# A change to a kernel

A Trainium2 kernel in raw Bass. Each change is traced through the code before it is run; then its result is given, and at the end why.

## The inputs

From the reference program:

~~~python
kernel_name = 'mk_adj_preln_d1_adj_r2_351932'
_drawn_inputs = setup_inputs
def setup_inputs(seed: int=0):
    np.random.seed(seed)
    _w = jnp.asarray
    def _rec_inputs():
        import jax
        import jax.numpy as jnp
        _gk = jax.random.key(seed)
        x = 0.0001732 + 1 * jax.random.normal(jax.random.fold_in(_gk, 1), (5120, 64), jnp.float32)
        _w = (1.0 + jnp.arange(5120, dtype=jnp.float32)) ** (-0.5)
        _w = _w / _w.mean()
        _pij = jnp.clip(0.00078125 * _w[:, None] * _w[None, :], 0.0, 1.0)
        _a = jax.random.uniform(jax.random.fold_in(_gk, 2), (5120, 5120)) < _pij
        _af = _a.astype(jnp.float32)
        _af = _af * jax.random.uniform(jax.random.fold_in(_gk, 3), (5120, 5120), jnp.float32, 0.05, 0.02)
        adj = _af
        return (x, adj)
    x, adj = _rec_inputs()
    def _L0_gnn_setup():
        import jax, jax.numpy as jnp
        import numpy as np
        N_USERS = 2048
        N_ITEMS = 3072
        EMB = 64
        LN_EPS = 1e-05
        key = jax.random.key(seed)
        ks = jax.random.split(key, 10)
        N = N_USERS + N_ITEMS
        ego = jax.random.normal(ks[0], (N, EMB), jnp.float32)
        adj = (jax.random.uniform(ks[1], (N, N), jnp.float32) < 0.01).astype(jnp.float32) * 0.02
        xav = float(np.sqrt(6.0 / (EMB + EMB)))
        W_u = jax.random.uniform(ks[2], (EMB, EMB), jnp.float32, -xav, xav)
        W_i = jax.random.uniform(ks[3], (EMB, EMB), jnp.float32, -xav, xav)
        diag_u = jax.random.uniform(ks[4], (N_USERS,), jnp.float32, 0.99, 1.01)
        diag_i = jax.random.uniform(ks[5], (N_ITEMS,), jnp.float32, 0.99, 1.01)
        par_u = jax.random.uniform(ks[6], (2,), jnp.float32, 0.0, 0.99)
        par_i = jax.random.uniform(ks[7], (2,), jnp.float32, 0.0, 0.99)
        ln_gamma = jnp.ones((EMB,), jnp.float32)
        ln_beta = jnp.zeros((EMB,), jnp.float32)
        return {'ego_embeddings': ego, 'adj': adj, 'W_u': W_u, 'diag_u': diag_u, 'par_u': par_u, 'W_i': W_i, 'diag_i': diag_i, 'par_i': par_i, 'ln_gamma': ln_gamma, 'ln_beta': ln_beta}
    _L0_gnn_all = _L0_gnn_setup()
    _L0_gnn_in = {k: v for k, v in _L0_gnn_all.items() if k in ('W_u', 'diag_u', 'par_u', 'W_i', 'diag_i', 'par_i', 'ln_gamma', 'ln_beta')}
    del _L0_gnn_all
    return {'x': x, 'adj': adj, 'L0_gnn_W_u': _L0_gnn_in['W_u'], 'L0_gnn_diag_u': _L0_gnn_in['diag_u'], 'L0_gnn_par_u': _L0_gnn_in['par_u'], 'L0_gnn_W_i': _L0_gnn_in['W_i'], 'L0_gnn_diag_i': _L0_gnn_in['diag_i'], 'L0_gnn_par_i': _L0_gnn_in['par_i'], 'L0_gnn_ln_gamma': _L0_gnn_in['ln_gamma'], 'L0_gnn_ln_beta': _L0_gnn_in['ln_beta']}
def setup_inputs(seed=0):
    import zlib
    import numpy as np
    out = dict(_drawn_inputs(seed))
    spreads = {'L0_gnn_ln_gamma': (1.0, 0.2), 'L0_gnn_ln_beta': (0.0, 0.1)}
    factors = {'L0_gnn_diag_u': 8.0, 'L0_gnn_W_i': 2.924, 'L0_gnn_diag_i': 8.0}
    for name, (base, spread) in spreads.items():
        noise = np.random.default_rng([zlib.crc32(name.encode()), seed]).standard_normal(out[name].shape)
        drawn = base * np.exp(spread * noise) if base else spread * noise
        out[name] = jnp.asarray(drawn.astype(out[name].dtype))
    for name, factor in factors.items():
        out[name] = (out[name] * factor).astype(out[name].dtype)
    return out
~~~

## The kernel

This version passes the check below. Lines that stand in the diff are not repeated here, as marked.

~~~python
from contextlib import ExitStack
import concourse.bass as bass
from concourse import mybir
P = 128
# ... lines 5 to 41 stand in the diff
        centre = sb("centre", [P, P])
        smalls = sb("smalls", [P, SMALL])
        diag_s = smalls[:, 0:TILES]
        par = smalls[:, TILES:TILES + 4].rearrange("p (n v) -> p n v", n=2)
        gamma_s = smalls[:, GAMMA:GAMMA + D]
# ... lines 47 to 123 stand in the diff
            return v.unsqueeze(2).to_broadcast([P, GT, d])
        block = ctx.enter_context(nc.Block())
        @block.sync
# ... lines 127 to 157 stand in the diff
        def _(pool):
            nc.gpsimd.memset(eps[:], LN_EPS).then_inc(s_eps, 1)
            nc.gpsimd.memset(across[:], 0.0).then_inc(s_idle, 1)
            nc.gpsimd.memset(ident[:], 0.0).then_inc(s_zero, 1)
# ... lines 162 to 172 stand in the diff
                pool.wait_ge(s_res_part, m + 1)
# ... lines 174 to 180 stand in the diff
                nc.gpsimd.memset(centre[half, half], -1.0 / D).then_inc(s_centre_part, 1)
# ... lines 182 to 191 stand in the diff
                act.wait_ge(s_centred, n + 1)
# ... lines 193 to 262 stand in the diff
                nc.vector.tensor_reduce(var[:, n % 2], squares[:, n % 2], AX.X, ALU.add).then_inc(s_var, 1)
            def inverse_deviation(n):
                dve.wait_ge(s_std, n + 1)
# ... lines 266 to 272 stand in the diff
                nc.vector.tensor_tensor(rstd_diag[:, m % 2], rstd[:, m % 2], diag_s[:, rows_of(m)],
                                        ALU.mult).then_inc(s_rstd_diag, 1)
                dve.wait_ge(s_rstd_diag, m + 1)
                if m >= 2:
# ... lines 277 to 306 stand in the diff
            for n, (lo, hi) in enumerate(((0, N_USERS // P), (N_USERS // P, TILES))):
                nc.vector.tensor_scalar(diag_s[:, lo:hi], diag_s[:, lo:hi], par[:, n, 0:1], par[:, n, 1:2],
                                        ALU.mult, ALU.mult).then_inc(s_scale, 1)
# ... lines 310 to 316 stand in the diff
                if m + 1 < GROUPS:
                    sum_squares(m + 1)
                if m + 2 < GROUPS:
# ... lines 320 to 350 stand in the diff
                last.then_inc(s_dh_across, 1)
            def dh_weights(m):
# ... lines 353 to 476 stand in the diff
    import numpy as np
    from concourse.bass_utils import run_bass_kernel_spmd
# ... lines 479 to 487 stand in the diff
        small[:, TILES + 2 * n:TILES + 2 * (n + 1)] = np.asarray(v)
        for d in range(2):
            at = GAMMA + 2 * D + P * n + D * d
            small[D * d:D * (d + 1), at:at + D] = np.asarray(w)
    small[:, GAMMA:GAMMA + D] = np.asarray(L0_gnn_ln_gamma)
    small[:, GAMMA + D:GAMMA + 2 * D] = np.asarray(L0_gnn_ln_beta)
# ... lines 494 to 505 stand in the diff
    out = nc.dram_tensor("out", (P, TILES, D), F32, kind="ExternalOutput").ap()
    gnn_layer(nc, *ins, out)
    got = run_bass_kernel_spmd(nc, [arrays], core_ids=[0]).results[0]["out"]
    return np.ascontiguousarray(np.swapaxes(got, 0, 1)).reshape(N, D)
~~~

## The check

Each version is built for the chip and then run in the instruction-level simulator with its race detector on. The run must end, and the outputs must be finite and agree with the reference within bounds. A version can fail by a data race, a semaphore race, a deadlock, NaN or inf, wrong values, a read of memory that it has not written, or a refusal by the build. The simulator fills memory that was never written with NaN and refuses most reads of bytes that still belong to an earlier tile.

## Change 1, to the kernel above

~~~diff
--- before.py
+++ after.py
@@ -5,37 +5,42 @@
 N = 5120
 D = 64
 N_USERS = 2048
-CHUNK = 512
-PANELS = N // CHUNK
-BLOCKS = CHUNK // P
-GROUPS = N // (2 * CHUNK)
-GT = 2 * BLOCKS
+Q = 32
+QUADRANTS = P // Q
+ROWS = 1024
+GROUPS = N // ROWS
+GT = ROWS // P
+HALF = GT // 2
+WIDE = 256
+PANELS = N // WIDE
+LAST = PANELS - 1
+BLOCKS = WIDE // P
+STRIPS = WIDE // Q
+TURNED = GROUPS - 1
+LOADED = GROUPS - 1
 TILES = N // P
-USER_GROUPS = N_USERS // (2 * CHUNK)
-TURNS = GROUPS * BLOCKS // 2
-FIRST_BOTH = ()
-LAST = PANELS - 1
-LAST_LOADED = (0, 1, 2, 3, 4)
-LAST_TURNED = [m for m in range(GROUPS) if m not in LAST_LOADED]
-LN_EPS = 1e-5
+USER_GROUPS = N_USERS // ROWS
+BANK = 512
 GAMMA = TILES + 4
 SMALL = GAMMA + 2 * D + 2 * P
-Q = 32
+WARM = 4
+LN_EPS = 1e-5
 F32 = mybir.dt.float32
-BF16 = mybir.dt.bfloat16
 ALU = mybir.AluOpType
 ACT = mybir.ActivationFunctionType
 AX = mybir.AxisListType
-def gnn_layer(nc, x, small, adj_rows, adj_cols, adj_last, out):
+def gnn_layer(nc, x, small, adj_rows, adj_cols, out):
     ctx = ExitStack()
     with ctx:
         def sb(name, shape):
             return ctx.enter_context(nc.sbuf_tensor(name, shape, F32))
+        def ps(name, shape):
+            return ctx.enter_context(nc.psum_tensor(name, shape, F32))
         def sem(name):
             return ctx.enter_context(nc.semaphore(name))
-        turned = sb("turned", [P, 2, GROUPS, BLOCKS, CHUNK])
-        direct = sb("direct", [P, GROUPS, BLOCKS, CHUNK])
-        cols = sb("cols", [P, GROUPS, BLOCKS, CHUNK])
+        natural = sb("natural", [P, 2, GROUPS, GT, WIDE])
+        strips = sb("strips", [P, 2, STRIPS, TURNED, GT, Q])
+        cols = sb("cols", [P, 2, 2, BLOCKS, BANK])
         xs = sb("xs", [P, TILES, D])
         e = sb("e", [P, TILES, D])
         ident = sb("ident", [P, P])
@@ -47,77 +52,86 @@
         beta_s = smalls[:, GAMMA + D:GAMMA + 2 * D]
         wdiag = smalls[:, GAMMA + 2 * D:SMALL].rearrange("p (n c) -> p n c", n=2)
         eps = sb("eps", [P, 1])
+        idle = sb("idle", [P, 1])
         centred = sb("centred", [P, 2, GT, D])
         squares = sb("squares", [P, 2, GT, D])
         scaled = sb("scaled", [P, 2, GT, D])
-        mean = sb("mean", [P, 2, GT])
+        h_in = sb("h_in", [P, 2, GT, D])
+        total = sb("total", [P, 2, GT])
         var = sb("var", [P, 2, GT])
         rstd = sb("rstd", [P, 2, GT])
         rstd_diag = sb("rstd_diag", [P, 2, GT])
-        idle = sb("idle", [P, 1])
-        across = sb("across", [P, 2, CHUNK])
-        t_across = sb("t_across", [P, CHUNK])
+        across = sb("across", [P, 2, BANK])
+        h_across = natural[:, 0, 0].rearrange("p t c -> p (t c)").rearrange("p (m k q i) -> p m k q i", m=TURNED,
+                                                                            k=HALF, q=QUADRANTS)
+        t_across = sb("t_across", [P, WIDE])
         t = sb("t", [P, 2, BLOCKS, D])
-        zeros = ctx.enter_context(nc.sbuf_tensor("zeros", [P, CHUNK], BF16))
-        h_acc = ctx.enter_context(nc.psum_tensor("h_acc", [P, GROUPS, CHUNK], F32))
-        t_acc = ctx.enter_context(nc.psum_tensor("t_acc", [P, CHUNK], F32))
-        turn = ctx.enter_context(nc.psum_tensor("turn", [P, 2, CHUNK], F32))
+        t_strips = centred
+        h_acc = ps("h_acc", [P, GROUPS, BANK])
+        t_acc = ps("t_acc", [P, 2, BANK])
+        t_turned = ps("t_turned", [P, BANK])
+        s_x = [sem(f"s_x{m}") for m in range(GROUPS)]
         s_small = sem("s_small")
-        s_turned = [[sem(f"s_turned{a}{m}") for m in range(GROUPS)] for a in range(2)]
-        s_direct = [sem(f"s_direct{m}") for m in range(GROUPS)]
-        s_cols = [sem(f"s_cols{m}") for m in range(GROUPS)]
-        s_x = s_cols
+        s_natural = [[sem(f"s_natural{a}{m}") for m in range(GROUPS)] for a in range(2)]
+        s_cols = [sem(f"s_cols{a}") for a in range(2)]
         s_eps = sem("s_eps")
+        s_idle = sem("s_idle")
         s_zero = sem("s_zero")
         s_ident = sem("s_ident")
         s_centre_part = sem("s_centre_part")
         s_centre = sem("s_centre")
-        s_sum = sem("s_sum")
-        s_idle = sem("s_idle")
-        s_rstd_diag = sem("s_rstd_diag")
+        s_scale = sem("s_scale")
+        s_total = sem("s_total")
         s_centred = sem("s_centred")
         s_squares = sem("s_squares")
         s_var = sem("s_var")
         s_std = sem("s_std")
         s_rstd = sem("s_rstd")
-        s_scale = sem("s_scale")
+        s_rstd_diag = sem("s_rstd_diag")
+        s_dh = sem("s_dh")
         s_h = sem("s_h")
-        s_dh = sem("s_dh")
         s_dh_across = sem("s_dh_across")
         s_dh_copied = sem("s_dh_copied")
         s_dhw = sem("s_dhw")
         s_e = sem("s_e")
         s_res_part = sem("s_res_part")
         s_res = sem("s_res")
-        s_first_done = sem("s_first_done")
-        s_group_done = sem("s_group_done")
-        s_turn_full = [sem(f"s_turn_full{b}") for b in range(2)]
-        s_turn_kept = [sem(f"s_turn_kept{b}") for b in range(2)]
+        s_first = sem("s_first")
+        s_strips = sem("s_strips")
         s_t_across = sem("s_t_across")
-        s_t_back = sem("s_t_back")
+        s_t_turned = sem("s_t_turned")
         s_t = sem("s_t")
-        s_o_across = sem("s_o_across")
+        s_t_strips = sem("s_t_strips")
+        s_loaded_done = sem("s_loaded_done")
+        s_strips_done = sem("s_strips_done")
+        s_strips_last = sem("s_strips_last")
+        s_o_low = sem("s_o_low")
+        s_o_high = sem("s_o_high")
+        s_o_loaded = sem("s_o_loaded")
         s_o_centred = sem("s_o_centred")
         s_o_gamma = sem("s_o_gamma")
         s_o_scaled = sem("s_o_scaled")
+        s_o_added = sem("s_o_added")
         s_o_done = sem("s_o_done")
         s_out = sem("s_out")
         def middle_steps(eng, step):
-            with eng.Fori(0, PANELS // 2 - 1) as i:
+            with eng.Fori(1, PANELS // 2 - 1) as i:
+                step(2 * i, 0, i)
                 step(2 * i + 1, 1, i)
-                step(2 * i + 2, 0, i + 1)
-        def turned_groups(g):
-            return LAST_TURNED if isinstance(g, int) and g == LAST else list(range(GROUPS))
-        def turns_before(g, m):
-            return TURNS * g + BLOCKS // 2 * (len(FIRST_BOTH) + turned_groups(g).index(m))
-        def turns_before_0(m, chunk):
-            return BLOCKS // 2 * (m + chunk + sum(n < m for n in FIRST_BOTH))
-        def cols_loads(g, m):
-            return g + 1 + (m not in FIRST_BOTH)
-        def turned_loads(a, half):
-            return half + 2 * a
-        def turned_into_0(m, chunk, b):
-            return (turned[:, 0, m, :, P * b:P * (b + 1)], cols[:, m, b].rearrange("p (k r) -> p k r", k=BLOCKS))[chunk]
+            step(LAST - 1, 0, LAST // 2)
+        def firsts(g, m):
+            return GROUPS * g + m + 1
+        def firsts_0(g, m):
+            if g == 0:
+                return (1, 3, 5, 7, 9)[m]
+            return (2, 4, 6, 8, 10)[m]
+        def out_bank(m):
+            return (t_acc[:, 0], t_acc[:, 1], h_acc[:, 0], h_acc[:, 1], h_acc[:, 2])[m]
+        def strips_across(half, q):
+            return (h_across[:, 2 * half:2 * half + 2, :, q:q + 2].rearrange("p m k q i -> p q (m k) i"),
+                    h_acc[:, q:q + 2, 2 * P * half:2 * P * (half + 1)].rearrange("p q (k i) -> p q k i", i=Q))
+        def residual(m):
+            return xs[:, rows_of(m), :].rearrange("p (s k) d -> p k s d", s=2)
         def rows_of(m):
             return slice(GT * m, GT * (m + 1))
         def by_tile(v, d=D):
@@ -127,31 +141,30 @@
         def _(sp):
             sp.dma_start(xs[:, 0:GT, :], x[:, 0:GT, :]).then_inc(s_x[0], 16)
             sp.dma_start(smalls[:], small).then_inc(s_small, 16)
-            def load(where, what, signal):
-                sp.dma_start(where.rearrange("p b c -> p (b c)"), what).then_inc(signal, 16)
-            def load_cols(g, m):
-                load(cols[:, m], adj_cols[g, m], s_cols[m])
-            def step(g, a):
+            def load_natural(g, m):
+                sp.dma_start(natural[:, g % 2, m].rearrange("p t c -> p (t c)"),
+                             adj_rows[g, m]).then_inc(s_natural[g % 2][m], 16)
+            def load_cols(g):
+                sp.dma_start(cols[:, g % 2].rearrange("p s b c -> p (s b c)"),
+                             adj_cols[g]).then_inc(s_cols[g % 2], 16)
+            for m in range(GROUPS):
+                for g in range(2):
+                    load_natural(g, m)
+            for g in range(2):
+                load_cols(g)
+            for g in range(2, PANELS):
                 for m in range(GROUPS):
-                    sp.wait_ge(s_group_done, GROUPS * (g - 1) + m + 1)
-                    load(turned[:, a, m], adj_rows[g, m, 0], s_turned[a][m])
-                    load(direct[:, m], adj_rows[g, m, 1], s_direct[m])
-                    if not (isinstance(g, int) and g == 1 and m in FIRST_BOTH):
-                        load_cols(g - 1, m)
-            for m in range(GROUPS):
-                load(turned[:, 1, m], adj_rows[0, m, 0], s_turned[1][m])
-                load(direct[:, m], adj_rows[0, m, 1], s_direct[m])
-            step(1, 1)
-            with sp.Fori(1, PANELS // 2) as i:
-                step(2 * i, 0)
-                step(2 * i + 1, 1)
-            for m in range(GROUPS):
-                sp.wait_ge(s_group_done, GROUPS * LAST + m + 1)
-                if m in LAST_LOADED:
-                    load(turned[:, 0, m], adj_last[LAST_LOADED.index(m)], s_turned[0][m])
-                load_cols(LAST, m)
-            for m in range(GROUPS):
-                sp.wait_ge(s_o_done, m + 1)
+                    sp.wait_ge(s_first, firsts_0(g - 2, m) if g < 4 else firsts(g - 2, m))
+                    if m < TURNED:
+                        sp.wait_ge(s_strips, TURNED * (g - 2) + m + 1)
+                    load_natural(g, m)
+                sp.wait_ge(s_loaded_done, g - 1)
+                load_cols(g)
+            for m in range(GROUPS):
+                if m < LOADED:
+                    sp.wait_ge(s_o_added, m + 1)
+                else:
+                    sp.wait_ge(s_o_done, 1)
                 sp.dma_start(out[:, rows_of(m), :], xs[:, rows_of(m), :]).then_inc(s_out, 16)
             sp.wait_ge(s_out, 16 * GROUPS)
         @block.gpsimd
@@ -162,11 +175,10 @@
             pool.wait_ge(s_zero, 1)
             nc.gpsimd.affine_select(out=ident[:], in_=ident[:], compare_op=ALU.not_equal, fill=1.0, base=0,
                                     pattern=[[-1, P]], channel_multiplier=1).then_inc(s_ident, 1)
-            nc.gpsimd.memset(zeros[:], 0.0).then_inc(s_zero, 1)
             nc.gpsimd.memset(centre[:], 0.0).then_inc(s_zero, 1)
             for m in range(GROUPS):
                 pool.wait_ge(s_h, m + 1)
-                nc.gpsimd.tensor_tensor(xs[:, rows_of(m), :], xs[:, rows_of(m), :], e[:, rows_of(m), :],
+                nc.gpsimd.tensor_tensor(xs[:, rows_of(m), :], xs[:, rows_of(m), :], h_in[:, m % 2],
                                         ALU.add).then_inc(s_res_part, 1)
             pool.wait_ge(s_small, 16)
             for m in range(GROUPS):
@@ -174,7 +186,7 @@
                 nc.gpsimd.tensor_tensor(xs[:, rows_of(m), :], xs[:, rows_of(m), :],
                                         beta_s.unsqueeze(1).to_broadcast([P, GT, D]),
                                         ALU.add).then_inc(s_res, 1)
-            pool.wait_ge(s_zero, 3)
+            pool.wait_ge(s_zero, 2)
             pool.wait_ge(s_res, GROUPS)
             for d in range(2):
                 half = slice(D * d, D * (d + 1))
@@ -182,10 +194,14 @@
             pool.wait_ge(s_centre_part, 2)
             nc.gpsimd.affine_select(out=centre[:], in_=centre[:], compare_op=ALU.not_equal, fill=1.0 - 1.0 / D,
                                     base=0, pattern=[[-1, P]], channel_multiplier=1).then_inc(s_centre, 1)
+            for m in range(LOADED):
+                pool.wait_ge(s_o_scaled, m + 1)
+                nc.gpsimd.tensor_tensor(residual(m), scaled[:, m % 2].rearrange("p (k s) d -> p k s d", s=2),
+                                        residual(m), ALU.add).then_inc(s_o_added, 1)
         @block.scalar
         def _(act):
             for m in range(1, GROUPS):
-                act.dma_start(xs[:, GT * m:GT * (m + 1), :], x[:, GT * m:GT * (m + 1), :]).then_inc(s_x[m], 16)
+                act.dma_start(xs[:, rows_of(m), :], x[:, rows_of(m), :]).then_inc(s_x[m], 16)
             act.wait_ge(s_eps, 1)
             nc.scalar.activation(idle[:], eps[:], ACT.Sqrt)
             def square(n):
@@ -193,70 +209,85 @@
                 if n >= 2:
                     act.wait_ge(s_var, n - 1)
                 nc.scalar.activation(squares[:, n % 2], centred[:, n % 2], ACT.Square).then_inc(s_squares, 1)
-            def square_out(m):
-                n = GROUPS + m
-                act.wait_ge(s_o_centred, m + 1)
-                act.wait_ge(s_var, n - 1)
-                nc.scalar.activation(squares[:, n % 2], turn[:, m % 2].rearrange("p (k d) -> p k d", d=D),
-                                     ACT.Square).then_inc(s_squares, 1)
             def std(n):
                 act.wait_ge(s_var, n + 1)
                 nc.scalar.activation(var[:, n % 2], var[:, n % 2], ACT.Sqrt, bias=eps[:],
                                      scale=1.0 / D).then_inc(s_std, 1)
+            def layer_input(m, tiles):
+                if tiles[0] == 0:
+                    act.wait_ge(s_rstd, m + 1)
+                    if m >= 2:
+                        act.wait_ge(s_e, m - 1)
+                        act.wait_ge(s_res_part, m - 1)
+                for k in tiles:
+                    last = nc.scalar.activation(h_in[:, m % 2, k], centred[:, m % 2, k], ACT.Relu,
+                                                scale=rstd[:, m % 2, k:k + 1])
+                if tiles[-1] == GT - 1:
+                    last.then_inc(s_h, 1)
             def dh_across(m):
                 act.wait_ge(s_dh_across, m + 1)
                 if m >= 2:
                     act.wait_ge(s_dhw, m - 1)
                 nc.scalar.copy(across[:, m % 2], h_acc[:, m]).then_inc(s_dh_copied, 1)
-            def keep_turn(g, a, m, b):
-                act.wait_ge(s_turn_full[b % 2], turns_before(g, m) + b // 2 + 1)
-                nc.scalar.copy(turned[:, a, m, :, P * b:P * (b + 1)],
-                               turn[:, b % 2].rearrange("p (k r) -> p k r", k=BLOCKS)
-                               ).then_inc(s_turn_kept[b % 2], 1)
-            def keep_t_across(g):
-                act.wait_ge(s_first_done, g + 1)
-                nc.scalar.copy(t_across[:], t_acc[:]).then_inc(s_t_across, 1)
+            def keep_t_across(g, a, done):
+                act.wait_ge(s_first, done)
+                if not (isinstance(g, int) and g == 0):
+                    act.wait_ge(s_t_turned, g)
+                nc.scalar.copy(t_across[:], t_acc[:, a, 0:WIDE]).then_inc(s_t_across, 1)
+            def spread_t(g, a):
+                act.wait_ge(s_t, g + 1)
+                for c in range(QUADRANTS):
+                    for q in range(QUADRANTS):
+                        into = t_strips[Q * q:Q * (q + 1), a].rearrange("p (b c) d -> p b c d", c=QUADRANTS)
+                        last = nc.scalar.copy(into[:, :, c], t[Q * c:Q * (c + 1), a])
+                last.then_inc(s_t_strips, 1)
             def step(g, a, half):
-                for m in range(GROUPS):
-                    if m == GROUPS - 1:
-                        keep_t_across(g)
-                    if m in turned_groups(g):
-                        for b in range(1, BLOCKS, 2):
-                            keep_turn(g, a, m, b)
-            def keep_turn_0(m, blocks):
-                for b in blocks:
-                    act.wait_ge(s_turn_full[b % 2], turns_before_0(m, 0) + b // 2 + 1)
-                    nc.scalar.copy(turned_into_0(m, 0, b), turn[:, b % 2].rearrange("p (k r) -> p k r", k=BLOCKS)
-                                   ).then_inc(s_turn_kept[b % 2], 1)
+                keep_t_across(g, a, firsts(g, GROUPS - 1))
+                spread_t(g, a)
             square(0)
             std(0)
             square(1)
-            for m in range(GROUPS):
+            layer_input(0, range(6))
+            dh_across(0)
+            layer_input(0, range(6, GT))
+            for m in range(1, GROUPS):
+                std(m)
+                if m + 1 < GROUPS:
+                    square(m + 1)
                 dh_across(m)
-                keep_turn_0(m, (0, 1))
-                if m + 1 < GROUPS:
-                    std(m + 1)
-                keep_turn_0(m, (2, 3))
-                if m + 2 < GROUPS:
-                    square(m + 2)
-            keep_t_across(0)
+                layer_input(m, range(GT))
+            for g in range(2):
+                keep_t_across(g, g, firsts_0(g, GROUPS - 1))
+            for g in range(2):
+                spread_t(g, g)
             middle_steps(act, step)
             step(LAST, LAST % 2, LAST // 2)
-            for m in range(GROUPS):
-                act.wait_ge(s_group_done, GROUPS * PANELS + m + 1)
-                if m >= 2:
-                    act.wait_ge(s_o_centred, m - 1)
-                nc.scalar.copy(across[:, m % 2], h_acc[:, m]).then_inc(s_o_across, 1)
+            def square_out(m):
+                n = GROUPS + m
+                act.wait_ge(s_o_centred, m + 1)
+                act.wait_ge(s_var, n - 1)
+                nc.scalar.activation(squares[:, n % 2], out_bank(m).rearrange("p (k d) -> p k d", d=D),
+                                     ACT.Square).then_inc(s_squares, 1)
+                std(n)
+            act.wait_ge(s_strips_last, 1)
+            for half in range(2):
+                nc.scalar.copy(*strips_across(half, 0)).then_inc(s_o_low, 1)
+            square_out(0)
+            square_out(1)
+            act.wait_ge(s_loaded_done, PANELS)
+            nc.scalar.copy(across[:, 0], h_acc[:, LOADED]).then_inc(s_o_loaded, 1)
+            for m in range(2, GROUPS):
                 square_out(m)
-                std(GROUPS + m)
         @block.vector
         def _(dve):
             def row_sums(m):
                 dve.wait_ge(s_x[m], 16)
-                nc.vector.tensor_reduce(mean[:, m % 2], xs[:, rows_of(m), :], AX.X, ALU.add).then_inc(s_sum, 1)
+                nc.vector.tensor_reduce(total[:, m % 2], xs[:, rows_of(m), :], AX.X, ALU.add).then_inc(s_total, 1)
             def centre_rows(m):
-                dve.wait_ge(s_sum, m + 1)
-                nc.vector.scalar_tensor_tensor(centred[:, m % 2], by_tile(mean[:, m % 2]), -1.0 / D,
+                dve.wait_ge(s_total, m + 1)
+                if m >= 2:
+                    dve.wait_ge(s_h, m - 1)
+                nc.vector.scalar_tensor_tensor(centred[:, m % 2], by_tile(total[:, m % 2]), -1.0 / D,
                                                xs[:, rows_of(m), :], ALU.mult, ALU.add).then_inc(s_centred, 1)
             def sum_squares(n):
                 dve.wait_ge(s_squares, n + 1)
@@ -266,7 +297,7 @@
                 nc.vector.reciprocal(rstd[:, n % 2], var[:, n % 2]).then_inc(s_rstd, 1)
                 dve.wait_ge(s_rstd, n + 1)
                 return by_tile(rstd[:, n % 2])
-            def layer_input(m):
+            def scaled_input(m):
                 inverse_deviation(m)
                 if m == 0:
                     dve.wait_ge(s_scale, 2)
@@ -277,30 +308,26 @@
                     dve.wait_ge(s_dh_across, m - 1)
                 nc.vector.scalar_tensor_tensor(scaled[:, m % 2], centred[:, m % 2], 0.0, by_tile(rstd_diag[:, m % 2]),
                                                ALU.max, ALU.mult).then_inc(s_dh, 1)
-                nc.vector.scalar_tensor_tensor(e[:, rows_of(m), :], centred[:, m % 2], 0.0, by_tile(rstd[:, m % 2]),
-                                               ALU.max, ALU.mult).then_inc(s_h, 1)
             def embed(m):
                 dve.wait_ge(s_dhw, m + 1)
-                dve.wait_ge(s_res_part, m + 1)
+                dve.wait_ge(s_h, m + 1)
                 nc.vector.tensor_tensor(e[:, rows_of(m), :], h_acc[:, m].rearrange("p (k d) -> p k d", d=D),
-                                        e[:, rows_of(m), :], ALU.add).then_inc(s_e, 1)
-            def keep_turn(g, a, m, b):
-                dve.wait_ge(s_turn_full[0], turns_before(g, m) + b // 2 + 1)
-                nc.vector.tensor_copy(turned[:, a, m, :, P * b:P * (b + 1)],
-                                      turn[:, 0].rearrange("p (k r) -> p k r", k=BLOCKS)
-                                      ).then_inc(s_turn_kept[0], 1)
+                                        h_in[:, m % 2], ALU.add).then_inc(s_e, 1)
+            def turn_strips(g, a, half, m):
+                dve.wait_ge(s_natural[a][m], 16 * (half + 1))
+                if not (isinstance(g, int) and g < 2):
+                    dve.wait_ge(s_strips_done, g - 1)
+                nc.vector.transpose(strips[:, a, :, m].rearrange("p c t i -> p t c i"),
+                                    natural[:, a, m].rearrange("p t (c j) -> p t c j", j=Q)).then_inc(s_strips, 1)
             def keep_t(g, a):
-                dve.wait_ge(s_t_back, g + 1)
-                nc.vector.tensor_reduce(t[:, a], t_acc[:].rearrange("p (b s d) -> p b d s", b=BLOCKS, s=2),
+                dve.wait_ge(s_t_turned, g + 1)
+                nc.vector.tensor_reduce(t[:, a], t_turned[:, 0:2 * WIDE // 2].rearrange("p (b s d) -> p b d s",
+                                                                                       b=BLOCKS, s=2),
                                         AX.X, ALU.add).then_inc(s_t, 1)
             def step(g, a, half):
-                for m in range(GROUPS):
-                    if m in turned_groups(g):
-                        keep_turn(g, a, m, 0)
-                    if m == GROUPS - 1:
-                        keep_t(g, a)
-                    if m in turned_groups(g):
-                        keep_turn(g, a, m, 2)
+                for m in range(TURNED):
+                    turn_strips(g, a, half, m)
+                keep_t(g, a)
             row_sums(0)
             centre_rows(0)
             dve.wait_ge(s_small, 16)
@@ -310,7 +337,7 @@
             row_sums(1)
             sum_squares(0)
             centre_rows(1)
-            layer_input(0)
+            scaled_input(0)
             for m in range(GROUPS):
                 if m + 2 < GROUPS:
                     row_sums(m + 2)
@@ -320,31 +347,39 @@
                     centre_rows(m + 2)
                 embed(m)
                 if m + 1 < GROUPS:
-                    layer_input(m + 1)
-            keep_t(0, 0)
+                    scaled_input(m + 1)
+                if m >= 1:
+                    turn_strips(0, 0, 0, m - 1)
+            for g in range(2):
+                keep_t(g, g)
+            for m in range(TURNED):
+                turn_strips(1, 1, 0, m)
             middle_steps(dve, step)
             step(LAST, LAST % 2, LAST // 2)
+            dve.wait_ge(s_strips_last, 1)
+            for half in range(2):
+                nc.vector.tensor_copy(*strips_across(half, 2)).then_inc(s_o_high, 1)
             gamma_rows = gamma_s.unsqueeze(1).to_broadcast([P, GT, D])
             for m in range(GROUPS):
-                n = GROUPS + m
-                sum_squares(n)
-                nc.vector.tensor_tensor(scaled[:, m % 2], turn[:, m % 2].rearrange("p (k d) -> p k d", d=D),
+                sum_squares(GROUPS + m)
+                if m >= 2:
+                    dve.wait_ge(s_o_added, m - 1)
+                nc.vector.tensor_tensor(scaled[:, m % 2], out_bank(m).rearrange("p (k d) -> p k d", d=D),
                                         gamma_rows, ALU.mult).then_inc(s_o_gamma, 1)
-                r = inverse_deviation(n)
+                r = inverse_deviation(GROUPS + m)
                 dve.wait_ge(s_o_gamma, m + 1)
                 nc.vector.tensor_tensor(scaled[:, m % 2], scaled[:, m % 2], r, ALU.mult).then_inc(s_o_scaled, 1)
-                dve.wait_ge(s_o_scaled, m + 1)
-                dve.wait_ge(s_res, m + 1)
-                res = xs[:, rows_of(m), :].rearrange("p (s b) d -> p b s d", s=2)
-                nc.vector.tensor_tensor(res, scaled[:, m % 2].rearrange("p (b s) d -> p b s d", s=2), res,
-                                        ALU.add).then_inc(s_o_done, 1)
+            dve.wait_ge(s_o_scaled, GROUPS)
+            dve.wait_ge(s_res, GROUPS)
+            nc.vector.tensor_tensor(residual(LOADED), scaled[:, LOADED % 2].rearrange("p (k s) d -> p k s d", s=2),
+                                    residual(LOADED), ALU.add).then_inc(s_o_done, 1)
         @block.tensor
         def _(pe):
             def dh_turn(m):
                 if m == 0:
                     pe.wait_ge(s_ident, 1)
                 pe.wait_ge(s_dh, m + 1)
-                for b in range(BLOCKS):
+                for b in range(HALF):
                     last = nc.tensor.transpose(h_acc[:, m, P * b:P * (b + 1)],
                                                scaled[:, m % 2, 2 * b:2 * b + 2, :].rearrange("p k d -> p (k d)"),
                                                ident[:])
@@ -353,124 +388,109 @@
                 if m == 0:
                     pe.wait_ge(s_small, 16)
                 pe.wait_ge(s_dh_copied, m + 1)
-                for b in range(BLOCKS):
+                for b in range(HALF):
                     last = nc.tensor.matmul(h_acc[:, m, P * b:P * (b + 1)], across[:, m % 2, P * b:P * (b + 1)],
                                             wdiag[:, int(m >= USER_GROUPS)], start=True, stop=True)
                 last.then_inc(s_dhw, 1)
-            def clear(m):
-                if m == 0:
-                    pe.wait_ge(s_zero, 2)
-                pe.wait_ge(s_e, m + 1)
-                nc.tensor.matmul(h_acc[:, m], zeros[:, 0:P], zeros[:], start=True, stop=False,
-                                 skip_group_check=True)
-            def first(g, buffer, loads, m):
-                pe.wait_ge(s_turned[buffer][m], 16 * loads)
-                pe.wait_ge(s_direct[m], 16 * (g + 1))
-                for k in range(BLOCKS):
-                    for s, rows in enumerate((turned[:, buffer, m, k], direct[:, m, k])):
-                        last = nc.tensor.matmul(t_acc[D * s:D * (s + 1), :], e[:, GT * m + BLOCKS * s + k, :], rows,
+            def first(g, a, half, m, ks=range(HALF)):
+                if ks[0] == 0:
+                    pe.wait_ge(s_natural[a][m], 16 * (half + 1))
+                for k in ks:
+                    for s in range(2):
+                        last = nc.tensor.matmul(t_acc[D * s:D * (s + 1), a, 0:WIDE], e[:, GT * m + HALF * s + k, :],
+                                                natural[:, a, m, HALF * s + k],
                                                 start=(m == 0 and k == 0),
-                                                stop=(m == GROUPS - 1 and k == BLOCKS - 1))
-                if m == GROUPS - 1:
-                    last.then_inc(s_first_done, 1)
-                return last
-            def turn_block(rows, b):
-                for k in range(BLOCKS):
-                    last = nc.tensor.transpose(turn[:, b % 2, P * k:P * (k + 1)], rows[:, k, P * b:P * (b + 1)],
+                                                stop=(m == GROUPS - 1 and k == HALF - 1))
+                if ks[-1] == HALF - 1:
+                    last.then_inc(s_first, 1)
+            def t_turn(g):
+                pe.wait_ge(s_t_across, g + 1)
+                if not (isinstance(g, int) and g == 0):
+                    pe.wait_ge(s_t, g)
+                for b in range(BLOCKS):
+                    last = nc.tensor.transpose(t_turned[:, P * b:P * (b + 1)], t_across[:, P * b:P * (b + 1)],
                                                ident[:])
-                last.then_inc(s_turn_full[b % 2], 1)
-            def turn_blocks(g, a, m, blocks):
-                for b in blocks:
-                    pe.wait_ge(s_turn_kept[b % 2], turns_before(g, m) + b // 2)
-                    turn_block(turned[:, a, m], b)
-            def turn_blocks_0(m, chunk, blocks):
-                if 0 in blocks:
-                    pe.wait_ge((s_turned[1][m], s_direct[m])[chunk], 16)
-                for b in blocks:
-                    before = turns_before_0(m, chunk) + b // 2
-                    if before:
-                        pe.wait_ge(s_turn_kept[b % 2], before)
-                    turn_block((turned[:, 1, m], direct[:, m])[chunk], b)
-            def second_waits(g, m):
-                pe.wait_ge(s_cols[m], 16 * cols_loads(g, m))
-                if m in turned_groups(g):
-                    for b in range(2):
-                        pe.wait_ge(s_turn_kept[b], turns_before(g, m) + 2)
-                else:
-                    pe.wait_ge(s_turned[0][m], 16 * (turned_loads(0, LAST // 2) + 1))
-                if m == 0:
-                    pe.wait_ge(s_t, g + 1)
-            def second(g, a, m, blocks):
-                for b in blocks:
-                    if m in turned_groups(g):
-                        chunk0 = turned[:, a, m, :, P * b:P * (b + 1)]
-                    else:
-                        chunk0 = turned[:, 0, m, b]
-                    for s, rows in enumerate((chunk0, cols[:, m, b])):
-                        last = nc.tensor.matmul(h_acc[D * s:D * (s + 1), m], t[:, a, b, :], rows, start=False,
+                last.then_inc(s_t_turned, 1)
+            def second_loaded(g, a, half):
+                pe.wait_ge(s_cols[a], 16 * (half + 1))
+                pe.wait_ge(s_t, g + 1)
+                for b in range(BLOCKS):
+                    for s in range(2):
+                        last = nc.tensor.matmul(h_acc[D * s:D * (s + 1), LOADED], t[:, a, b, :], cols[:, a, s, b],
+                                                start=(isinstance(g, int) and g == 0 and b == 0),
                                                 stop=(isinstance(g, int) and g == LAST and b == BLOCKS - 1),
                                                 skip_group_check=True)
+                last.then_inc(s_loaded_done, 1)
+            def second_strips(g, a):
+                pe.wait_ge(s_strips, TURNED * (g + 1))
+                pe.wait_ge(s_t_strips, g + 1)
+                for c in range(STRIPS):
+                    for q in range(QUADRANTS):
+                        part = slice(Q * q, Q * (q + 1))
+                        for s in range(2):
+                            rows = strips[part, a, c, :, HALF * s:HALF * (s + 1)].rearrange("p m k i -> p m (k i)")
+                            last = nc.tensor.matmul(h_acc[D * s:D * (s + 1), q],
+                                                    t_strips[part, a, c, :], rows,
+                                                    start=(isinstance(g, int) and g == 0 and c == 0),
+                                                    stop=(isinstance(g, int) and g == LAST and c == STRIPS - 1),
+                                                    skip_group_check=True)
                 return last
-            def t_turn(g):
-                pe.wait_ge(s_t_across, g + 1)
-                for b in range(BLOCKS):
-                    last = nc.tensor.transpose(t_acc[:, P * b:P * (b + 1)], t_across[:, P * b:P * (b + 1)], ident[:])
-                    if isinstance(g, int) and g == 0 and b == 0:
-                        last.then_inc(s_group_done, 1)
-                last.then_inc(s_t_back, 1)
             def step(g, a, half):
                 for m in range(GROUPS):
-                    if m == 0:
-                        pe.wait_ge(s_t, g)
-                    first(g, a, turned_loads(a, half), m)
-                    turns = m in turned_groups(g)
-                    if turns:
-                        turn_blocks(g, a, m, (0, 1))
-                    second_waits(g - 1, m)
-                    second(g - 1, 1 - a, m, (0, 1))
-                    if m == GROUPS - 1:
-                        t_turn(g)
-                    if turns:
-                        turn_blocks(g, a, m, (2, 3))
-                    second(g - 1, 1 - a, m, (2, 3)).then_inc(s_group_done, 1)
+                    first(g, a, half, m)
+                second_loaded(g - 1, 1 - a, half - 1 + a)
+                t_turn(g)
+                second_strips(g - 1, 1 - a).then_inc(s_strips_done, 1)
             def out_turn(m):
                 if m == 0:
                     pe.wait_ge(s_centre, 1)
-                pe.wait_ge(s_o_across, m + 1)
-                if m >= 2:
-                    pe.wait_ge(s_squares, GROUPS + m - 1)
-                    pe.wait_ge(s_o_gamma, m - 1)
+                    pe.wait_ge(s_t_across, PANELS)
+                if m == LOADED:
+                    pe.wait_ge(s_o_loaded, 1)
                 else:
-                    pe.wait_ge(s_turn_kept[m], TURNS * LAST + BLOCKS // 2 * (len(FIRST_BOTH) + len(LAST_TURNED)))
-                for b in range(BLOCKS):
-                    last = nc.tensor.matmul(turn[:, m % 2, P * b:P * (b + 1)],
-                                            across[:, m % 2, P * b:P * (b + 1)], centre[:], start=True, stop=True)
+                    half = 0 if m < 2 else 1
+                    pe.wait_ge(s_o_low, half + 1)
+                    pe.wait_ge(s_o_high, half + 1)
+                for k in range(HALF):
+                    part = across[:, 0, P * k:P * (k + 1)] if m == LOADED else h_across[:, m, k].rearrange(
+                        "p q i -> p (q i)")
+                    last = nc.tensor.matmul(out_bank(m)[:, P * k:P * (k + 1)], part, centre[:], start=True, stop=True)
                 last.then_inc(s_o_centred, 1)
             pe.wait_ge(s_idle, 1)
-            for q in range(P // Q):
-                rows = slice(Q * q, Q * (q + 1))
-                for s in range(2):
-                    nc.tensor.matmul(h_acc[D * s:D * (s + 1), q], across[rows, 0, 0:D], across[rows, 0, :],
-                                     start=True, stop=True)
-            for m in range(GROUPS):
-                dh_turn(m)
-                turn_blocks_0(m, 0, (0, 1))
-                dh_weights(m)
-                turn_blocks_0(m, 0, (2, 3))
-                clear(m)
-                last = first(0, 1, 1, m)
+            for _ in range(WARM):
+                for q in range(QUADRANTS):
+                    part = slice(Q * q, Q * (q + 1))
+                    for s in range(2):
+                        nc.tensor.matmul(h_acc[D * s:D * (s + 1), q], across[part, 0, 0:D], across[part, 0, :],
+                                         start=True, stop=True)
+            dh_turn(0)
+            dh_weights(0)
+            for m in range(GROUPS):
+                pe.wait_ge(s_e, m + 1)
+                first(0, 0, 0, m)
                 if m + 1 < GROUPS:
-                    last.then_inc(s_group_done, 1)
+                    dh_turn(m + 1)
+                    first(1, 1, 0, m, range(2))
+                    dh_weights(m + 1)
+                    first(1, 1, 0, m, range(2, HALF))
+                else:
+                    first(1, 1, 0, m)
             t_turn(0)
+            t_turn(1)
+            second_loaded(0, 0, 0)
+            second_strips(0, 0).then_inc(s_strips_done, 1)
             middle_steps(pe, step)
-            step(LAST, LAST % 2, LAST // 2)
-            for m in range(GROUPS):
-                second_waits(LAST, m)
-                second(LAST, LAST % 2, m, (0, 1))
-                if m >= 1:
-                    out_turn(m - 1)
-                second(LAST, LAST % 2, m, (2, 3)).then_inc(s_group_done, 1)
-            out_turn(GROUPS - 1)
+            for m in range(GROUPS):
+                first(LAST, LAST % 2, LAST // 2, m)
+            t_turn(LAST)
+            second_strips(LAST - 1, 0).then_inc(s_strips_done, 1)
+            second_strips(LAST, 1).then_inc(s_strips_last, 1)
+            second_loaded(LAST - 1, 0, LAST // 2)
+            out_turn(0)
+            out_turn(1)
+            second_loaded(LAST, 1, LAST // 2)
+            for m in range(2, GROUPS):
+                out_turn(m)
 def kernel(x, adj, L0_gnn_W_u, L0_gnn_diag_u, L0_gnn_par_u, L0_gnn_W_i, L0_gnn_diag_i, L0_gnn_par_i,
            L0_gnn_ln_gamma, L0_gnn_ln_beta):
     import concourse.bacc as bacc
@@ -479,9 +499,8 @@
     def tiles(v):
         v = np.asarray(v)
         return np.ascontiguousarray(np.swapaxes(v.reshape(TILES, P, *v.shape[1:]), 0, 1))
-    by_rows = np.asarray(adj).reshape(GROUPS, 2, BLOCKS, P, PANELS, CHUNK)
-    by_cols = np.asarray(adj).reshape(GROUPS, 2, CHUNK, PANELS, BLOCKS, P)[:, 1]
-    last_by_cols = np.asarray(adj).reshape(GROUPS, 2, CHUNK, PANELS, BLOCKS, P)[:, 0, :, LAST]
+    by_rows = np.asarray(adj).reshape(GROUPS, GT, P, PANELS, WIDE)
+    by_cols = np.asarray(adj)[ROWS * LOADED:].reshape(2, BANK, PANELS, BLOCKS, P)
     small = np.zeros((P, SMALL), np.float32)
     small[:, 0:TILES] = tiles(np.concatenate([np.asarray(L0_gnn_diag_u), np.asarray(L0_gnn_diag_i)]))
     for n, (w, v) in enumerate(((L0_gnn_W_u, L0_gnn_par_u), (L0_gnn_W_i, L0_gnn_par_i))):
@@ -494,12 +513,8 @@
     arrays = {
         "x": tiles(x),
         "small": small,
-        "adj_rows": np.ascontiguousarray(by_rows.transpose(4, 0, 1, 3, 2, 5)).reshape(
-            PANELS, GROUPS, 2, P, BLOCKS * CHUNK),
-        "adj_cols": np.ascontiguousarray(by_cols.transpose(2, 0, 4, 3, 1)).reshape(
-            PANELS, GROUPS, P, BLOCKS * CHUNK),
-        "adj_last": np.ascontiguousarray(last_by_cols[list(LAST_LOADED)].transpose(0, 3, 2, 1)).reshape(
-            len(LAST_LOADED), P, BLOCKS * CHUNK),
+        "adj_rows": np.ascontiguousarray(by_rows.transpose(3, 0, 2, 1, 4)).reshape(PANELS, GROUPS, P, GT * WIDE),
+        "adj_cols": np.ascontiguousarray(by_cols.transpose(2, 4, 0, 3, 1)).reshape(PANELS, P, 2 * BLOCKS * BANK),
     }
     nc = bacc.Bacc("TRN2", target_bir_lowering=False, num_devices=1)
     ins = [nc.dram_tensor(name, a.shape, F32, kind="ExternalInput").ap() for name, a in arrays.items()]
~~~

### Trace

1. Hunks in order.
 - Constants: panels become 256 columns wide (`WIDE`), `PANELS`=20, `LAST`=19, `STRIPS`=8, `TURNED`=`LOADED`=4.
 - Tensors: `turned`/`direct` become `natural`; `strips`, `h_in` and `total` are new; `cols` is resized. `h_across` aliases `natural[:, 0, 0]` and `t_strips` aliases `centred`. PSUM is `h_acc` (5 banks), `t_acc` (2), `t_turned` (1).
 - Semaphores are renamed. `middle_steps` runs g=2..18.
 - SP: new load loop. Pool: adds `h_in`, plus a final `s_o_added` loop. ACT: `layer_input`, `spread_t`, tail. DVE: `turn_strips`, `keep_t`, tail. PE: the whole schedule. Host: new layouts.

2. Space. In bytes per partition: `natural` 81920, `strips` 65536, `cols` 16384, `xs`+`e` 20480, `ident`+`centre` 1024, `smalls` 428*4=1712, `eps`+`idle` 8, `centred`/`squares`/`scaled`/`h_in` 16384, four small statistics 256, `across` 4096, `t_across` 1024, `t` 1024. The sum is 209848. The Trainium skill puts usable space at about 208 KiB, 212992, so it fits even with the two 4-byte tensors padded. PSUM is 5+2+1=8 banks, exactly full.

3. Do the natural loads overwrite data still in use? PE runs `first(0,m)` then `first(1,m)`, so `s_first` is 2m+1 and 2m+2, matching `firsts_0`. From g=2 the count is 5g+m+1, matching `firsts`. SP also waits `s_strips` ≥ 4(g-2)+m+1. DVE emits strips of panel 0, then 1, then each step, so that count is exact. m=4 is never stripped and needs only `s_first`. Arrival: g=18 waits 16*(9+1)=160 on `s_natural[0][m]`, ten loads. Each reload is issued only after the previous one was consumed.

4. `cols`: the load of g waits `s_loaded_done` ≥ g-1, which is `second_loaded(g-2)`. In a step the half argument is `half - 1 + a`: for g=2 it is 0 for panel 1, for g=3 it is 1 for panel 2, both right. The tail uses 9 for panels 18 and 19, i.e. 160.

5. Startup: is there a cycle between ACT and DVE? `centre_rows(2)` waits `s_h` ≥ 1. ACT reaches it through `layer_input(0, range(6))`, which needs `s_rstd` 1 (set in `scaled_input(0)`, before the loop), then `dh_across(0)`, which needs PE's `dh_turn(0)` after `s_dh` 1. All are issued earlier. For m=1, `std(1)` needs `s_var` 2, given by DVE before `centre_rows(2)`; `square(2)` follows that; `scaled_input(1)` gets `s_std` 2; PE passes `s_e` 1, runs `first` and then `dh_turn(1)`. At m=4 PE waits `s_e` 5 after `dh_weights(4)`, issued in trip 3. No cycle.

6. `h_in[:, m % 2]`: for m≥2, ACT waits `s_e` and `s_res_part` ≥ m-1, so both readers of group m-2 have finished. `rstd[:, n % 2]` rewritten at n=2 waits `s_std` 3, and ACT issues `std(2)` after `layer_input(1)`. The skill states ACT is strict FIFO, so the earlier reads are behind it. `centred` is rewritten only after `s_h` ≥ m-1.

7. First panels: `t_turn(0)` needs `s_t_across` 1 (`s_first` 9). ACT's second copy waits `s_t_turned` 1, protecting `t_across`. `t_turn(1)` waits `s_t` 1, so `t_turned` has been reduced. DVE then runs `keep_t(1)` and strips panel 1. PE's `second_strips(0)` needs `s_strips` 4 and `s_t_strips` 1, both reachable.

8. Steady trip g=2. `first(2)` starts over `t_acc[:, 0]`, already copied since `t_turn(0)` waited for that copy. `second_loaded(1)` follows, then `t_turn(2)` waits `s_t_across` 3 and `s_t` 2, then `second_strips(1)`. DVE's `turn_strips(2)` waits `s_strips_done` ≥ 1, `second_strips(0)`, the last reader of that half. At g=19 it waits 18, given at the end of step 18.

9. Is `t_strips` overwritten early? `spread_t(g)` waits `s_t` g+1, hence `t_turn(g)`, which PE issues after `second_strips(g-2)`; the skill says matmuls complete in program order. `t[:, a]` is safe the same way: PE's `second_loaded(g-2)` precedes `t_turn(g)`, and ACT's spread of g-2 was awaited by `second_strips(g-2)`. The alias with `centred` is closed through `s_dh` and `s_h` → `s_e` → `first` → `s_t`. All four q by four c copies fill every partition and strip, so no byte is read unwritten.

10. Strip indexing. The transpose puts `natural[32q+i, t, 32c+j]` at `strips[32q+j, c, m, t, i]`; views are [128,8,8,32] on both sides. The output steps are t 32, c 1024, i 1, three free dimensions, in 32×32 blocks as the skill describes for VectorE. `spread_t` puts `t[32c+j, b]` at strip 4b+c of every quadrant. The contraction over j and c covers all 256 columns. The result in bank q is (m,k,i), 512 wide.

11. PSUM accumulation. Row tile q writes only bank q; s picks partitions 0-63 or 64-127. Different row tiles therefore never share a bank, which the skill forbids at one time. `start` falls at g=0, c=0 once per bank and half, clearing whole quadrants of that half only; later c add. `second_loaded` starts at b=0 of panel 0 in bank 4. `embed` has drained all banks through `s_e` 5. In `first`, start falls at m=0,k=0 once per half, and panels 0 and 1 use separate banks.

12. `keep_t`: `t_turned[:, 0:256]` has b=2,s=2,d=64; reduction over s matches the two column halves. Host layouts give (panel, group, p, tile, column) and (panel, p, s, b, row), matching the destinations.

13. Tail: `h_across` overwrites `natural[:, 0, 0]` after `s_strips_last`. That follows `first(18)` on PE and `s_strips` ≥ 80, so panel 18's transposes are done; panel 19 is in half 1. The copies map [128,2,8,32] from banks q..q+1; (m k) merges since 4*128=512. ACT reads banks 0,1 and DVE 2,3.

14. `out_turn(0)` and `(1)` write `t_acc` after `s_t_across` 20. `out_turn(2)` writes `h_acc[:, 0]` only after both copies reach 2, so DVE and ACT have left banks 0-3. `second_loaded(19)` in bank 4 precedes ACT's copy through `s_loaded_done` 20, and `out_turn(4)` waits `s_o_loaded`. ACT squares each bank before DVE reads it, by `s_squares`.

15. `scaled` is reused at m≥2 after `s_o_added` ≥ m-1. Pool entered that loop after `s_res` 5. Group 4 is added by DVE after `s_o_scaled` 5. `(k s)` against `(s k)` views agree with tile 4s+k. SP stores after `s_o_added` m+1 or `s_o_done`. Pool's `s_zero` now totals 2, the waited value.

16. Forecast: every changed hazard has a closing wait. The riskiest new access is `spread_t` into the aliased `t_strips`, closed by `act.wait_ge(s_t, g + 1)` together with PE order. The remaining doubt is builder acceptance of the multi-dimensional float32 `nc.vector.transpose`, on which the Trainium skill does not say more. The version should pass.

Verdict before the run: it passes the check (chance of passing: 80 in 100).

### Result

The version passed the check. It also gave the right result on a Trainium2 chip.

## Why change 1 passed

A near version was refused by the build:

~~~text
AssertionError: ran out of SBUF while allocating tensor t_strips (dt.float32[128, 2, 8, 64]); need 4096B, have 2912B (base=226432, top=229344)
  line 504, in kernel: gnn_layer(nc, *ins, out)
  line 70, in gnn_layer: t_strips = sb("t_strips", [P, 2, STRIPS, D])
  line 37, in sb: return ctx.enter_context(nc.sbuf_tensor(name, shape, F32))
~~~

From that version to this one (the hunks that bear on the fault; 12 others are left out):

~~~diff
--- before.py
+++ after.py
@@ -64,9 +63,9 @@
         rstd_diag = sb("rstd_diag", [P, 2, GT])
         across = sb("across", [P, 2, BANK])
-        h_across = natural[:, 0, 0].rearrange("p t c -> p (t c)").rearrange("p (q m k i) -> p q m k i", q=QUADRANTS,
-                                                                             m=TURNED, k=HALF)
+        h_across = natural[:, 0, 0].rearrange("p t c -> p (t c)").rearrange("p (m k q i) -> p m k q i", m=TURNED,
+                                                                            k=HALF, q=QUADRANTS)
         t_across = sb("t_across", [P, WIDE])
         t = sb("t", [P, 2, BLOCKS, D])
-        t_strips = sb("t_strips", [P, 2, STRIPS, D])
+        t_strips = centred
         h_acc = ps("h_acc", [P, GROUPS, BANK])
         t_acc = ps("t_acc", [P, 2, BANK])
~~~

The easiest break is SBUF space. The listed tensors of this version come to 209848 bytes per partition before padding, close to the roughly 208 KiB (212992 bytes) that the Trainium skill gives as usable.

The near version allocated `t_strips = sb("t_strips", [P, 2, STRIPS, D])`, which is 2·8·64·4 = 4096 bytes. Its message reports `need 4096B, have 2912B`. If its other tensors are those of this version, its raw sum is 213944 bytes, above 212992. Here `t_strips = centred` adds nothing, since it names memory already allocated, and `centred` has the shape that is needed: `GT` and `STRIPS` are both 8.

The alias must also be free of overlap in time. The last reads of `centred` are in `scaled_input` and `layer_input`. `embed` waits for `s_dhw`, which follows `s_dh`, and for `s_h`. PE waits `s_e` before each `first(0, 0, 0, m)`, and `spread_t` waits `s_t`, so `act.wait_ge(s_t, g + 1)` puts the first write into `t_strips` after those reads. Reuse within a half is ordered too: `t_turn(g)` is issued after `second_strips(g-2)`, and the Trainium skill says matmuls complete in program order. The tail squares PSUM banks and does not return to `centred`.

The rule for space comes from the message and the skill's size table; the rule for the alias comes from the code's waits.

The trace in hindsight. The forecast was right. Step 2 decided the space question: its sum of 209848 is exact, and with the alias no 4096-byte tensor is added, which is what separates this version from the refused one. Step 9 closed the alias itself through `s_dh`, `s_h`, `s_e`, `first` and `s_t`, and step 16 named it as the riskiest access. The trace did not say that the alias is what makes the space sum fit. The result settles the doubt in step 16: the build accepts the multi-dimensional float32 `nc.vector.transpose`, and the version gave the right result on the chip.

To carry over. When a change aliases a new buffer onto an old one in a nearly full SBUF, add up the bytes with and without the alias, then follow the waits from the old buffer's last reader to the new buffer's first write.
